# A change to a kernel

A Trainium2 kernel in raw Bass. Each change is traced through the code before it is run; then its result is given, and at the end why.

## The inputs

From the reference program:

~~~python
kernel_name = 'mk_xattn_seq_d4_seqx_r8_7bd52a'
~~~

The reference program's inputs, by name, type and shape:

~~~text
x: float32 [32, 56, 256]
ctx_2048: float32 [32, 1500, 256]
mask_Bx1xSxS2_ff0: float32 [32, 1, 56, 1500]
mask_BxS2_ik0: int32 [32, 1500]
L0_xattn_Wq: float32 [256, 256]
L0_xattn_bq: float32 [256]
L0_xattn_Wk: float32 [256, 64]
L0_xattn_bk: float32 [64]
L0_xattn_Wv: float32 [256, 64]
L0_xattn_bv: float32 [64]
L0_xattn_Wo: float32 [256, 256]
L0_xattn_bo: float32 [256]
L0_xattn_gamma: float32 [256]
L0_xattn_beta: float32 [256]
L1_xattn_ln1_w: float32 [256]
L1_xattn_ln1_b: float32 [256]
L1_xattn_ln2_w: float32 [256]
L1_xattn_ln2_b: float32 [256]
L1_xattn_maa_x: float32 [256]
L1_xattn_maa_w1: float32 [256, 160]
L1_xattn_maa_w2: float32 [5, 32, 256]
L1_xattn_maa_stack: float32 [5, 256]
L1_xattn_time_decay: float32 [256]
L1_xattn_decay_w1: float32 [256, 64]
L1_xattn_decay_w2: float32 [64, 256]
L1_xattn_faaaa: float32 [32, 8]
L1_xattn_Wr: float32 [256, 256]
L1_xattn_Wk: float32 [256, 256]
L1_xattn_Wv: float32 [256, 256]
L1_xattn_Wg: float32 [256, 256]
L1_xattn_Wo: float32 [256, 256]
L1_xattn_gn_w: float32 [256]
L1_xattn_gn_b: float32 [256]
L1_xattn_ffn_maa_k: float32 [256]
L1_xattn_ffn_maa_r: float32 [256]
L1_xattn_ffn_Wk: float32 [256, 256]
L1_xattn_ffn_Wr: float32 [256, 256]
L1_xattn_ffn_Wv: float32 [256, 256]
L2_xattn_q_w: float32 [256, 256]
L2_xattn_q_b: float32 [256]
L2_xattn_kv_w: float32 [256, 512]
L2_xattn_kv_b: float32 [512]
L2_xattn_out_w: float32 [256, 256]
L2_xattn_out_b: float32 [256]
L2_xattn_postnorm_w: float32 [256]
L2_xattn_mlp_w1: float32 [256, 1024]
L2_xattn_mlp_b1: float32 [1024]
L2_xattn_mlp_w2: float32 [1024, 256]
L2_xattn_mlp_b2: float32 [256]
L3_xattn_ln1_w: float32 [256]
L3_xattn_ln1_b: float32 [256]
L3_xattn_ln2_w: float32 [256]
L3_xattn_ln2_b: float32 [256]
L3_xattn_maa_x: float32 [256]
L3_xattn_maa_w1: float32 [256, 160]
L3_xattn_maa_w2: float32 [5, 32, 256]
L3_xattn_maa_stack: float32 [1, 5, 256]
L3_xattn_time_decay: float32 [256]
L3_xattn_td_w1: float32 [256, 64]
L3_xattn_td_w2: float32 [64, 256]
L3_xattn_u: float32 [32, 8, 1]
L3_xattn_Wr: float32 [256, 256]
L3_xattn_Wk: float32 [256, 256]
L3_xattn_Wv: float32 [256, 256]
L3_xattn_Wg: float32 [256, 256]
L3_xattn_Wo: float32 [256, 256]
L3_xattn_gn_w: float32 [256]
L3_xattn_gn_b: float32 [256]
L3_xattn_ffn_maa_k: float32 [256]
L3_xattn_ffn_maa_r: float32 [256]
L3_xattn_Wfk: float32 [256, 256]
L3_xattn_Wfr: float32 [256, 256]
L3_xattn_Wfv: float32 [256, 256]
~~~

## The kernel

This version passes the check below. Parts that the changes do not touch are left out, as marked.

~~~python
import numpy as np
from contextlib import ExitStack
import concourse.bass as bass
from concourse import mybir
from concourse.alu_op_type import AluOpType as ALU
F32 = mybir.dt.float32
BF16 = mybir.dt.bfloat16
I32 = mybir.dt.int32
ACT = mybir.ActivationFunctionType
AX_X = mybir.AxisListType.X
P = 128
B, L, E = 32, 56, 256
S = 1500
KC = E // P
T = B * L
PAIRS = B // 2
HALF = 64
NEG_BIG = -3.0e38
KVH, G, HD = 8, 4, 8
ST = 125
NT = S // ST
SC = 500
NC = S // SC
NJ = KVH // 2
QW = G * L
PW = 2 * QW
NR = NJ * PW // (2 * L)
K_PIECES = (0, 0, 0, 1, 1, 2)
Q_PIECES = (0, 1, 2, 0, 1, 0)
NS = len(K_PIECES)
SROWS = 16 * NS
MROWS = SROWS + 3
def natural(b):
    return HALF * (b % 2)
def wait_apart(eng, passed, which, value):
    eng.wait_ge(which, value)
    eng.sem_inc(passed, 1)
def clear(nc, sems):
    with nc.Block() as block:
        @block.gpsimd
        def _(pool):
            for s in sems:
                pool.sem_clear(s)
def layer0(nc, x_nat, a, passed):
    q_scr = nc.dram_tensor("q_scr", [NS, KVH * HD, B, 2, QW], BF16).ap()
    k_scr = nc.dram_tensor("k_scr", [2, NS, KVH * HD, S], BF16).ap()
    sems = []
    with ExitStack() as ctx:
        def sb(name, shape, dt=F32):
            return ctx.enter_context(nc.sbuf_tensor(name, shape, dt))
        def sem(name):
            sems.append(ctx.enter_context(nc.semaphore(name)))
            return sems[-1]
        ident = sb("ident", [P, P])
        identb = sb("identb", [P, P], BF16)
        wq = sb("wq", [P, KC, G, KVH * HD])
        bq = sb("bq", [KVH * HD, G])
        wkv = sb("wkv", [P, KC, P])
        bkv = sb("bkv", [P, 1])
        wo = sb("wo", [P, 2 * G, E])
        bo = sb("bo", [P, E])
# ... lines 62 to 68 stand in the diff
        ks = [sb(f"ks{i}", [MROWS, NJ, S], BF16) for i in range(2)]
        qs = [sb(f"qs{i}", [MROWS, NJ, 2, QW], BF16) for i in range(2)]
        vp = [sb(f"vp{i}", [ST, NT, KVH, 32]) for i in range(2)]
        mask = [sb(f"mask{i}", [2 * L, S]) for i in range(2)]
        probs = [sb(f"probs{i}", [ST, NJ, PW]) for i in range(2)]
        masked = sb("masked", [2 * L, 2, SC])
        part_max = sb("part_max", [2 * L, NR, NC])
        row_max = sb("row_max", [2 * L, NR])
        neg_rest = sb("neg_rest", [2 * L, NR])
        neg_piece = sb("neg_piece", [2 * L, 3, NR], BF16)
        neg_t = sb("neg_t", [3 * NR, 2 * L], BF16)
        mask_abs = sb("mask_abs", [2 * L, S], BF16)
        mask_sum = sb("mask_sum", [2 * L, 1])
        flag = sb("flag", [1, 2], I32)
        o_raw = sb("o_raw", [P, PW])
        den_inv = sb("den_inv", [P, PW])
# ... lines 85 to 186 stand in the diff
        vt_mm, vt_read, row_mm, row_read = map(sem, "vt_mm vt_read row_mm row_read".split())
        chain, neg_mm, negt_done = map(sem, "chain neg_mm negt_done".split())
        abs_done, flag_mm, flag_done = map(sem, "abs_done flag_mm flag_done".split())
        score_mm, probs_done, pv_mm, acc_read = map(sem, "score_mm probs_done pv_mm acc_read".split())
        den_mm, inv_done, norm_done, out_mm, x_done = map(sem, "den_mm inv_done norm_done out_mm x_done".split())
        STEP_ROWS = (2, 4, 4, 4, 5, 4, 4, 4, 4, 4, 5, 4)
        INV_PARTS = 4
        KV_STEPS, DEN_STEP, MID_STEP, TURN_STEPS, OUT_STEP, FLAG_STEP = (1, 2, 3), 4, 5, (6, 7, 8), 9, 10
        ROWS_BY = [sum(STEP_ROWS[:t + 1]) for t in range(NT)] + [NR * NC]
        CHAIN = 5
        q_view = q_scr.rearrange("s (q j) b h n -> b (s q) j h n", j=NJ)
        k_view = k_scr.rearrange("i s (q j) x -> i (s q) j x", j=NJ)
        def store_k(sp, par):
            for r in range(3):
                slots = [s for s in range(NS) if K_PIECES[s] == r]
                sp.dma_start(k_scr[par, slots[0]:slots[-1] + 1].rearrange("s d x -> d s x"),
                             k_piece[:, r:r + 1].to_broadcast([KVH * HD, len(slots), S])).then_inc(k_out, 16)
        ctx_view = a["ctx_t"].rearrange("b (c p) s -> b p c s", p=P)
        m_view = a["mask0"]
        def at(ap, b):
# ... lines 207 to 212 stand in the diff
                if prev:
                    wait_apart(sp, passed, score_mm, 24 * b)
                sp.wait_ge(k_out, 48 * (b + 2))
                sp.dma_start(ks[nx][0:SROWS], k_view[nx]).then_inc(k_in, 16)
                sp.dma_start(qs[nx][0:SROWS], q_view[bass.ds(b + 1, 1)].rearrange("o p j h n -> p (o j) h n"))\
                  .then_inc(q_in, 16)
# ... lines 219 to 239 stand in the diff
                if not isinstance(wait, int) or wait > 0:
                    pe.wait_ge(probs_done, wait)
                def products(with_mask):
                    for i in (2 * half, 2 * half + 1):
                        mm = pe.matmul(ps[0:ST, i, 0:PW], ks[par][:, i, t * ST:(t + 1) * ST],
                                       qs[par][:, i].rearrange("p h n -> p (h n)"), start=True, stop=not with_mask)
                        if with_mask:
                            mm = pe.matmul(ps[0:ST, i, 0:PW], mask[par][0:L, t * ST:(t + 1) * ST], mask_sel[:],
# ... lines 248 to 253 left out
        def pe_pv(pe, b, t, par, halves=(0, 1)):
            if t == 0 and 0 in halves:
                pe.wait_ge(vt_read, 3 * (b + 1))
                if not isinstance(b, int) or b > 0:
# ... lines 258 to 267 left out
        def pe_rows(pe, n, par, lo, hi):
            for u in range(lo, hi):
# ... lines 270 to 274 left out
                pe.matmul(ps[0:2 * L, FRONT[u % 2], 0:SC], qs[par][0:SROWS, j, h, gp * 2 * L:(gp + 1) * 2 * L],
                          ks[par][0:SROWS, j, c * SC:(c + 1) * SC], start=True, stop=True).then_inc(row_mm, 1)
        def pe_body(pe, b, par, prev, cur, front, front2, ctx3):
            nx = 1 - par
            if cur:
                wait_apart(pe, passed, flag_done, b + 1)
                masked_cur = pe.value_load(flag[0:1, par:par + 1], min_val=0, max_val=1)
            def turn_v(c):
# ... lines 283 to 286 left out
                else:
                    pe.wait_ge(kv_read, NC * (b + 3))
                pe.wait_ge(kv_read, NC * (b + 2))
# ... lines 290 to 295 left out
            if cur:
                wait_apart(pe, passed, chain, CHAIN * (b + 1))
                pe.transpose(ps[0:3 * NR, MISC, :].bitcast(BF16)[:, 0:2 * L], neg_piece[:].rearrange("p r n -> p (r n)"),
                             identb[0:2 * L, 0:2 * L]).then_inc(neg_mm, 1)
# ... lines 300 to 306 left out
            for t in range(1, NT):
# ... lines 308 to 328 left out
                if prev and t == DEN_STEP:
                    pe.wait_ge(acc_read, b)
                    if front2:
                        pe.wait_ge(kv_read, NC * (b + 3))
# ... lines 333 to 336 left out
                    pe.matmul(ps[:, MISC, 0:PW], den_sel[:], o_raw[:], start=True, stop=True).then_inc(den_mm, 1)
# ... lines 338 to 351 left out
                for _ in range(max(STEP_ROWS)):
                    row()
                if front and t == FLAG_STEP:
# ... lines 355 to 358 left out
                    wait_apart(pe, passed, abs_done, b + 2)
                    pe.matmul(ps[0:1, MISC, 0:1], mask_sum[0:L], ones[0:L], start=True, stop=True).then_inc(flag_mm, 1)
            if front:
                pe_rows(pe, b + 1, nx, ROWS_BY[NT - 1], ROWS_BY[NT])
        def act_scores(act, b, t):
            for i in range(2):
                act.wait_ge(score_mm, 24 * b + 2 * t + i + 1)
                wait = 12 * b + t - 1
                if not isinstance(wait, int) or wait > 0:
# ... lines 368 to 385 stand in the diff
                act.wait_ge(negt_done, b + 1)
                for r in range(3):
                    act.dma_start(qs[par][SROWS + r:SROWS + r + 1].rearrange("p j h n -> p (j h n)"),
                                  neg_t[r * NR:(r + 1) * NR, :]).then_inc(neg_in, 16)
            if prev:
                act.wait_ge(pv_mm, NT * b)
                act.wait_ge(norm_done, b)
                act.activation(o_raw[:], ps[:, ACC, 0:PW], ACT.Copy).then_inc(acc_read, 1)
            if cur:
                act_scores(act, b, 0)
            for t in range(1, NT):
                if cur:
                    act_scores(act, b, t)
                if front2 and t in KV_STEPS:
                    if cur and t == KV_STEPS[0]:
                        act.wait_ge(split_done, b + 1)
                        act.wait_ge(vt_mm, 3 * (b + 1))
                    kv_evacuate(act, b + 2, KV_STEPS.index(t), kv_t[par])
# ... lines 404 to 413 left out
        def dve_body(dve, b, par, prev, cur, front, front2, ctx3):
            nx = 1 - par
            def reduce_rows(step, then=None):
                for u in range(ROWS_BY[step - 1] if step else 0, ROWS_BY[step]):
                    r, c = divmod(u, NC)
                    wait_apart(dve, passed, row_mm, NR * NC * (b + 1) + u + 1)
# ... lines 420 to 425 left out
            if cur:
# ... lines 427 to 429 left out
                dve.tensor_copy(neg_t[:], ps[0:3 * NR, MISC, :].bitcast(BF16)[:, 0:2 * L]).then_inc(negt_done, 1)
# ... lines 431 to 433 left out
            for t in range(1, NT):
                inverses = iter(range(INV_PARTS) if prev and t == DEN_STEP + 1 else ())
                def invert():
                    i = next(inverses, None)
                    if i is not None:
# ... lines 439 to 442 left out
                        dve.reciprocal(den_inv[:, part], ps[:, MISC, part]).then_inc(inv_done, 1)
# ... lines 444 to 447 left out
                if front and t in TURN_STEPS:
# ... lines 449 to 452 left out
                    dve.tensor_copy(vp[nx][:, 4 * c:4 * c + 4, :, 0:HD],
                                    ps[0:ST, MISC, :].rearrange("p (t h) -> p t h", t=4)[:, :, HALF:P]
                                    .rearrange("p t (k d) -> p t k d", d=HD)).then_inc(vt_read, 1)
                if prev and t == OUT_STEP:
# ... lines 457 to 459 left out
                    rows = x_nat[first:first + L, bass.ds(tile, 1), :].rearrange("p o e -> p (o e)")
                    dve.tensor_tensor(rows, ps[first:first + L, MISC, 0:E], rows, ALU.add).then_inc(x_done, 1)
                if front and t == FLAG_STEP:
                    dve.wait_ge(flag_mm, b + 2)
                    dve.tensor_scalar(flag[0:1, nx:nx + 1], ps[0:1, MISC, 0:1], 0.0, None,
                                      ALU.is_gt).then_inc(flag_done, 1)
            if front:
                reduce_rows(NT)
                k = CHAIN * (b + 1)
                dve.wait_ge(row_read, NR * NC * (b + 2))
                if not isinstance(b, int) or b >= 0:
                    dve.wait_ge(neg_mm, b + 1)
                dve.tensor_reduce(row_max[:], part_max[:], AX_X, ALU.max).then_inc(chain, 1)
                dve.wait_ge(chain, k + 1)
                dve.tensor_scalar(neg_piece[:, 0], row_max[:], -1.0, None, ALU.mult).then_inc(chain, 1)
                dve.wait_ge(chain, k + 2)
                dve.scalar_tensor_tensor(neg_rest[:], row_max[:], -1.0, neg_piece[:, 0], ALU.mult,
                                         ALU.subtract).then_inc(chain, 1)
                dve.wait_ge(chain, k + 3)
# ... lines 479 to 490 stand in the diff
            if prev:
                pool.wait_ge(inv_done, INV_PARTS * b)
                pool.wait_ge(out_mm, b)
                pool.tensor_tensor(o_n[:], o_raw[:], den_inv[:], ALU.mult).then_inc(norm_done, 1)
        def all_bodies(eng, body):
            def one(b, par):
                known = isinstance(b, int)
                body(eng, b, par, not known or b >= 1, not known or 0 <= b < B, not known or b + 1 < B,
                     not known or b + 2 < B, not known or b + 3 < B)
            one(-1, 1)
            one(0, 0)
            with eng.Fori(1, B - 4, 2) as b:
                one(b, 1)
                one(b + 1, 0)
            for b in range(B - 3, B + 1):
                one(b, b % 2)
# ... lines 507 to 531 stand in the diff
                all_bodies(dve, dve_body)
# ... lines 533 to 539 stand in the diff
CP = CB // 2
N = CB * L
H, HS = 32, 8
MIX = (1, 0, 2, 3, 4)
VEC = ("ln1_w", "ln1_b", "ln2_w", "ln2_b", "maa_x", "m0", "m1", "m2", "m3", "m4", "td", "gn_w", "gn_b", "u",
       "fmk", "fmr")
LN_EPS = 1e-5
# ... lines 547 to 562 left out
def rwkv(nc, x_nat, a, tag, after_layer0, passed):
    sems = []
    with ExitStack() as ctx:
        def sb(name, shape, dt=F32):
            return ctx.enter_context(nc.sbuf_tensor(f"{tag}_{name}", shape, dt))
        def sem(name):
            sems.append(ctx.enter_context(nc.semaphore(f"{tag}_{name}")))
            return sems[-1]
        ident = sb("ident", [P, P])
# ... lines 572 to 576 left out
        wr, wk, wv, wg, wo, fk, fr, fv = [sb(n, [P, KC, E]) for n in "wr wk wv wg wo fk fr fv".split()]
# ... lines 578 to 622 left out
        kk = sb("kk", [P, KC, N + 8])
        r_th = sb("r_th", [P, 2, 2 * E])
        rv = sb("rv", [P, 2, 2 * E])
        ps = ctx.enter_context(nc.psum_tensor(f"ps_{tag}", [P, 8, 512], F32))
        made = {n: sem(n + "_made") for n in PRODUCTS}
        used = {n: sem(n + "_used") for n in PRODUCTS}
# ... lines 629 to 631 left out
        s = {n: sem(n) for n in names}
        order = product_order()
        bank = {}
        before = {}
# ... lines 636 to 650 left out
        with nc.Block() as block:
            @block.sync
            def _(sp):
                for dst, name in loads:
                    sp.dma_start(dst[:], a[name]).then_inc(s["loaded"], 16)
                sp.wait_ge(s["loaded"], 16 * len(loads))
            @block.tensor
            def _(pe):
                pe.wait_ge(s["loaded"], 16 * len(loads))
                pe.wait_ge(s["preset"], 6)
# ... lines 661 to 772 left out
            def _(act):
# ... lines 774 to 782 left out
                def chunk(c):
# ... lines 784 to 786 left out
                    for k in range(KC):
                        src = ps[:, bank["xt", k], :].rearrange("p (b l) -> p b l", l=HALF)[:, :, 0:L]
                        read("xt", c, k, by_batch(xn[:, k]), ACT.Identity, src, scale=v(k, "ln1_w"),
                             bias=v(k, "ln1_b")).then_inc(used["xt"], 1)
# ... lines 791 to 810 left out
                    for k in range(KC):
                        src = ps[:, bank["xt2", k], :].rearrange("p (b l) -> p b l", l=HALF)[:, :, 0:L]
                        read("xt2", c, k, by_batch(xn[:, k]), ACT.Identity, src, scale=v(k, "ln2_w"),
                             bias=v(k, "ln2_b")).then_inc(used["xt2"], 1)
# ... lines 815 to 822 left out
            def _(dve):
# ... lines 824 to 956 left out
            def _(pool):
                sets = [(eps[:, 0:1], LN_EPS), (eps[:, 1:2], 1e-6), (w[:], 0.0), (og[:, :, N:N + 8], 0.0),
# ... lines 959 to 987 left out
                        pool.tensor_tensor(kk[:, k, 0:N], relu[:, k], relu[:, k], ALU.mult).then_inc(s["kk"], 1)
# ... lines 989 to 994 left out
SQ = S // NQ
# ... lines 996 to 1004 left out
def latent_attention(nc, x_nat, y_nat, a, passed):
    mb_scr = nc.dram_tensor("mb_scr", [B, NQ, SQ], F32).ap()
    sems = []
    with ExitStack() as ctx:
        def sb(name, shape, dt=F32):
            return ctx.enter_context(nc.sbuf_tensor("c_" + name, shape, dt))
        def sem(name):
            sems.append(ctx.enter_context(nc.semaphore("c_" + name)))
            return sems[-1]
        ident = sb("ident", [P, P])
        identb = sb("identb", [P, P], BF16)
# ... lines 1016 to 1033 left out
        ps = ctx.enter_context(nc.psum_tensor("ps_c", [P, 8, 512], F32))
# ... lines 1035 to 1037 left out
        with ExitStack() as early:
            x_t = early.enter_context(nc.sbuf_tensor("c_x_t", [P, KC, T], F32))
            loaded, turned, copied, made, kept, neg, act_row, act_t, fl, bt, yb, mb_out = [
                sem("0_" + n)
                for n in "loaded turned copied made kept neg act_row act_t fl bt yb mb_out".split()]
            CW = T // 4
            G4 = PAIRS // 4
            UNITS = [(c, m) for c in range(4) for m in range(6)]
            with nc.Block() as block:
                @block.sync
                def _(sp):
                    for dst, name in loads:
                        sp.dma_start(dst[:], a[name]).then_inc(loaded, 16)
                    sp.wait_ge(neg, 1)
                    sp.dma_start(mb_scr.rearrange("b q s -> (b q) s"), mask_b[:]).then_inc(mb_out, 16)
                    sp.wait_ge(mb_out, 16)
                @block.tensor
                def _(pe):
                    pe.wait_ge(loaded, 16 * len(loads))
                    for c in range(4):
                        for k in range(KC):
                            for g in range(G4):
                                mm = pe.transpose(ps[:, 2 * c + k, g * P:(g + 1) * P],
                                                  x_nat[:, c * G4 + g, k * P:(k + 1) * P], ident[:])
                            mm.then_inc(turned, 1)
                    for n, (c, m) in enumerate(UNITS):
                        pe.wait_ge(copied, 2 * c + 2)
                        if n < 8:
                            pe.wait_ge(copied, n + 1)
                        else:
                            pe.wait_ge(kept, n - 7)
                        for k in range(KC):
                            w = q_w[:, k, m * P:(m + 1) * P] if m < 2 else kv_w[:, k, (m - 2) * P:(m - 1) * P]
                            mm = pe.matmul(ps[:, n % 8, 0:CW], w, x_t[:, k, c * CW:(c + 1) * CW],
                                           start=(k == 0), stop=(k == KC - 1))
                        mm.then_inc(made, 1)
                    pe.wait_ge(act_row, 1)
                    pe.wait_ge(kept, len(UNITS) - 7)
                    pe.transpose(ps[0:1, 0, 0:P], active[:], ident[:]).then_inc(act_t, 1)
                @block.scalar
                def _(act):
                    act.wait_ge(loaded, 16 * len(loads))
                    for c in range(4):
                        for k in range(KC):
                            act.wait_ge(turned, 2 * c + k + 1)
                            act.activation(x_t[:, k, c * CW:(c + 1) * CW].rearrange("p (b l) -> p b l", l=L),
                                           ps[:, 2 * c + k, :].rearrange("p (b l) -> p b l", l=HALF)[:, :, 0:L],
                                           ACT.Copy).then_inc(copied, 1)
                    for n, (c, m) in enumerate(UNITS):
                        act.wait_ge(made, n + 1)
                        if m < 2:
                            dst, bias = qt[:, m, c * CW:(c + 1) * CW], q_b[:, m:m + 1]
                        else:
                            dst, bias = kv_lat[:, m - 2, c * CW:(c + 1) * CW], kv_b[:, m - 2:m - 1]
                        act.activation(dst, ps[:, n % 8, 0:CW], ACT.Identity, bias=bias).then_inc(kept, 1)
                @block.vector
                def _(dve):
                    dve.wait_ge(loaded, 16 * len(loads))
                    dve.tensor_copy(identb[:], ident[:]).then_inc(bt, 1)
                    dve.tensor_scalar(mask_b[:], mask_i[:], 0.0, MASKED, ALU.is_equal, ALU.mult).then_inc(neg, 1)
                    dve.tensor_scalar(mask_a[:], mask_i[:], 0.0, None, ALU.not_equal).then_inc(fl, 1)
                    dve.wait_ge(fl, 1)
                    dve.tensor_reduce(active[:], mask_a[:], AX_X, ALU.max).then_inc(act_row, 1)
                    dve.tensor_scalar(bias_t[:], mask_ti[:], 0.0, MASKED, ALU.is_equal, ALU.mult).then_inc(bt, 1)
                    dve.tensor_tensor(y_nat[:], x_nat[:], out_b[:].unsqueeze(1).to_broadcast([P, PAIRS, E]),
                                      ALU.add).then_inc(yb, 1)
                    dve.wait_ge(act_t, 1)
                    active_q = ps[0:1, 0, 0:P].rearrange("o (b q) -> o b q", q=NQ)
                    for i, part in enumerate(PARTS):
                        dve.tensor_reduce(part_active[:, :, i], active_q[:, :, part[0]:part[-1] + 1], AX_X, ALU.max)\
                           .then_inc(fl, 1)
                    dve.wait_ge(fl, 1 + len(PARTS))
                    dve.tensor_copy(flags[:], part_active[:]).then_inc(fl, 1)
# ... lines 1111 to 1134 left out
        preset, neg_in = sem("preset"), sem("neg_in")
        ctx_in = [sem(f"ctx_in{i}") for i in range(2)]
# ... lines 1137 to 1139 left out
        kv_mm, kv_rd, vt_mm, vt_rd, row_mm, row_rd = map(sem, "kv_mm kv_rd vt_mm vt_rd row_mm row_rd".split())
# ... lines 1141 to 1146 left out
        ctx_view = a["ctx_t"].rearrange("b (c p) s -> b p c s", p=P)
# ... lines 1148 to 1198 left out
        def pe_body(pe, b, par, one, two, three):
# ... lines 1200 to 1206 left out
            def keys(i, part):
                n0 = b * NQ + part[0]
                with pe.If(flag[i]):
                    for q in part:
                        n = b * NQ + q
                        context, _ = arrived(pe, b, par, q, 0)
# ... lines 1213 to 1311 left out
        def act_body(act, b, par, one, two, three):
# ... lines 1313 to 1321 left out
            if one:
                for i, part in enumerate(PARTS):
                    with act.If(flag_of(act, b, i)):
                        if plus(b - 1):
                            act.wait_ge(sc_mm, KC * TILES * (b - 1))
                        for q in part:
                            for m in range(4):
                                act.wait_ge(kv_mm, 4 * (b * NQ + q) + m + 1)
                                dst = kt[par][:, m, q * SQ:(q + 1) * SQ] if m < KC else vt_q[:, m - KC]
# ... lines 1331 to 1348 left out
        def dve_body(dve, b, par, one, two, three):
# ... lines 1350 to 1353 left out
            def quarter(q):
# ... lines 1355 to 1360 left out
                _, mask_add = arrived(dve, b, par, q, 1)
# ... lines 1362 to 1451 left out
        with nc.Block() as block:
            @block.sync
            def _(sp):
                sp.wait_ge(preset, 4)
                load_last(sp, 0, 0)
                all_bodies(sp, sp_body, B - 2)
            @block.tensor
            def _(pe):
                pe.wait_ge(preset, 4)
                pe.sem_inc(out_mm, 1)
                all_bodies(pe, pe_body, B)
            @block.scalar
            def _(act):
                all_bodies(act, act_body, B)
            @block.vector
            def _(dve):
                dve.sem_inc(y_done, 1)
                all_bodies(dve, dve_body, B)
            @block.gpsimd
            def _(pool):
                sets = [(neg_row[:], 0.0), (ones3[:], 0.0), (ones3[0:3], 1.0), (ones_v[:], 1.0)]
                for n, (where, value) in enumerate(sets):
                    pool.memset(where, value).then_inc(preset, 1)
                    pool.wait_ge(preset, n + 1)
                pool.sem_inc(o_sem, O_STEPS)
                all_bodies(pool, pool_body, B)
        clear(nc, sems)
def mlp(nc, x_nat, y_nat, a):
    GM = 4
    NM = GM * P
    with ExitStack() as ctx:
        def sb(name, shape, dt=F32):
            return ctx.enter_context(nc.sbuf_tensor("m_" + name, shape, dt))
        ident = sb("ident", [P, P])
# ... lines 1486 to 1500 left out
        ps = ctx.enter_context(nc.psum_tensor("ps_m", [P, 8, 512], F32))
        sems = loaded, preset, squared, rms_set, rrms_set, based, normed, turned, yt_set, hid_mm, hid, out_mm, out_rd = [
            ctx.enter_context(nc.semaphore("m_" + n)) for n in
# ... lines 1504 to 1506 left out
        with nc.Block() as block:
            @block.sync
            def _(sp):
                for dst, name in loads:
                    sp.dma_start(dst[:], a[name]).then_inc(loaded, 16)
                sp.wait_ge(loaded, 16 * len(loads))
            @block.gpsimd
            def _(pool):
                pool.memset(eps[:], RMS_EPS).then_inc(preset, 1)
            @block.tensor
            def _(pe):
# ... lines 1518 to 1547 left out
            def _(act):
                act.wait_ge(loaded, 16 * len(loads))
                for g in range(PAIRS):
                    if g >= 2:
                        act.wait_ge(squared, g - 1)
                    act.activation(square[:, g % 2], y_nat[:, g], ACT.Square,
                                   accum_out=sum_sq[:, g:g + 1]).then_inc(squared, 1)
                act.wait_ge(preset, 1)
                act.wait_ge(squared, PAIRS)
                act.activation(rms[:], sum_sq[:], ACT.Sqrt, scale=1.0 / E, bias=eps[:]).then_inc(rms_set, 1)
                with act.Fori(0, PAIRS // GM) as c:
                    for k in range(KC):
                        act.wait_ge(turned, KC * c + k + 1)
                        act.activation(yt[:, k], ps[:, k], ACT.Identity, scale=norm_w[:, k:k + 1]).then_inc(yt_set, 1)
                    for m in range(FC):
                        act.wait_ge(hid_mm, FC * c + m + 1)
                        if m == 0:
                            act.wait_ge(out_mm, c + 1)
                        act.activation(h[:, m], ps[:, 2 + m % 4], ACT.Gelu_apprx_tanh,
                                       bias=b1[:, m:m + 1]).then_inc(hid, 1)
            @block.vector
            def _(dve):
                dve.wait_ge(loaded, 16 * len(loads))
                dve.tensor_tensor(x_nat[:], x_nat[:], b2[:].unsqueeze(1).to_broadcast([P, PAIRS, E]),
                                  ALU.add).then_inc(based, 1)
                dve.wait_ge(rms_set, 1)
                dve.reciprocal(rrms[:], rms[:]).then_inc(rrms_set, 1)
                dve.wait_ge(rrms_set, 1)
                dve.wait_ge(based, 1)
                def normalise(c, g):
                    if later(c):
                        dve.wait_ge(turned, KC * c)
                    tile = bass.ds(c * GM + g, 1)
                    dve.tensor_scalar(yn[:, g], y_nat[:, tile, :].rearrange("p o e -> p (o e)"), rrms[:, tile], None,
                                      ALU.mult).then_inc(normed, 1)
                def output_rows(c):
                    dve.wait_ge(out_mm, c + 2)
                    for i in range(2):
                        rows = x_nat[:, bass.ds(c * GM + 2 * i, 2), :].rearrange("p g e -> p (g e)")
                        dve.tensor_tensor(rows, ps[:, 6 + i], rows, ALU.add).then_inc(out_rd, 1)
                dve.sem_inc(out_rd, 2)
                for g in range(GM):
                    normalise(0, g)
                with dve.Fori(0, PAIRS // GM - 1) as c:
                    for g in range(GM):
                        normalise(c + 1, g)
                    output_rows(c)
                output_rows(PAIRS // GM - 1)
# ... lines 1596 to 1602 left out
def layout(i):
# ... lines 1604 to 1618 left out
    wo = np.zeros((NJ, 32, 2, G, E), np.float32)
# ... lines 1620 to 1628 left out
    d["mask_sel"] = np.tile(np.eye(L, dtype=np.float32), (1, 2 * G))
    for tag, src, n in (("b", "L1_xattn_", {"u": "faaaa", "dw1": "decay_w1", "dw2": "decay_w2", "fk": "ffn_Wk",
                                           "fr": "ffn_Wr", "fv": "ffn_Wv"}),
                        ("d", "L3_xattn_", {"u": "u", "dw1": "td_w1", "dw2": "td_w2", "fk": "Wfk", "fr": "Wfr",
                                           "fv": "Wfv"})):
# ... lines 1634 to 1664 left out
    d["st"] = c[:, 0:2].reshape(B, 2, KC, P).transpose(3, 1, 2, 0)
    d["s0"] = c[:, 2:2 + HS].reshape(B, KC, P, HS).transpose(2, 1, 3, 0)
    kv_w, kv_b = i["L2_xattn_kv_w"].reshape(E, E, 2), i["L2_xattn_kv_b"].reshape(E, 2)
    d["c_kv_w"] = rows_first(np.concatenate([kv_w[:, :, 0], kv_w[:, :, 1]], 1))
    d["c_kv_b"] = np.concatenate([kv_b[:, 0], kv_b[:, 1]]).reshape(4, P).T
    d["c_q_w"], d["c_q_b"] = rows_first(i["L2_xattn_q_w"]), i["L2_xattn_q_b"].reshape(KC, P).T
    d["c_out_w"], d["c_out_b"] = rows_first(i["L2_xattn_out_w"]), np.broadcast_to(i["L2_xattn_out_b"], (P, E))
    d["head_scale"] = np.kron(np.eye(8, dtype=np.float32), np.ones((HD2, 1), np.float32)) / np.float32(HD2)
    d["odd_mask"] = np.kron(np.tile(np.eye(2, dtype=np.float32), (4, 1)), np.ones((HD2, 1), np.float32))
    mask = i["mask_BxS2_ik0"]
    d["mask_q"] = mask.reshape(B * NQ, SQ)
    d["mask_t"] = mask.reshape(B, NT, ST).transpose(2, 0, 1)
    d["mlp_w1"], d["mlp_b1"] = rows_first(i["L2_xattn_mlp_w1"]), i["L2_xattn_mlp_b1"].reshape(FC, P).T
    d["mlp_w2"], d["mlp_b2"] = rows_first(i["L2_xattn_mlp_w2"]), np.broadcast_to(i["L2_xattn_mlp_b2"], (P, E))
    d["postnorm"] = i["L2_xattn_postnorm_w"].reshape(KC, P).T
    return d
def program(nc, a, out):
    with nc.sbuf_tensor("x_nat", [P, PAIRS, E], F32) as x_nat, nc.semaphore("stored") as stored, \
            nc.semaphore("passed") as passed:
        layer0(nc, x_nat, a, passed)
        rwkv(nc, x_nat, a, "b", True, passed)
        with nc.sbuf_tensor("y_nat", [P, PAIRS, E], F32) as y_nat:
            latent_attention(nc, x_nat, y_nat, a, passed)
            mlp(nc, x_nat, y_nat, a)
        rwkv(nc, x_nat, a, "d", False, passed)
        with nc.Block() as block:
            @block.sync
            def _(sp):
                for par in range(2):
                    sp.dma_start(out.rearrange("(g r) l e -> r l g e", r=2)[par],
                                 x_nat[HALF * par:HALF * par + L]).then_inc(stored, 16)
                sp.wait_ge(stored, 32)
def kernel(**inputs):
    import numpy as _np
    import concourse.bacc as _bacc
# ... lines 1700 to 1709 left out
    out = nc.dram_tensor("out_0", (B, L, E), F32, kind="ExternalOutput").ap()
# ... lines 1711 to 1713 left out
~~~

## The check

Each version is built for the chip and then run in the instruction-level simulator with its race detector on. The run must end, and the outputs must be finite and agree with the reference within bounds. A version can fail by a data race, a semaphore race, a deadlock, NaN or inf, wrong values, a read of memory that it has not written, or a refusal by the build. The simulator fills memory that was never written with NaN and refuses most reads of bytes that still belong to an earlier tile.

## Change 1, to the kernel above

~~~diff
--- before.py
+++ after.py
@@ -62,7 +62,7 @@
         den_sel = sb("den_sel", [P, P])
         mask_sel = sb("mask_sel", [L, PW])
         ones = sb("ones", [P, 1])
-        ctx_t = sb("ctx_t", [P, KC, T])
+        ctx_t = sb("ctx_t", [P, KC, S])
         kv_t = [sb(f"kv_t{i}", [P, S]) for i in range(2)]
         k_piece = sb("k_piece", [KVH * HD, 3, S], BF16)
         k_rest = sb("k_rest", [KVH * HD, S])
@@ -85,102 +85,6 @@
         o_n = sb("o_n", [P, PW])
         ps = ctx.enter_context(nc.psum_tensor("ps_a", [P, 8, 512], F32))
         FRONT, ACC, MISC = (4, 5), 6, 7
-        CH = 8
-        CW = CH * L
-        with ExitStack() as early:
-            q32 = early.enter_context(nc.sbuf_tensor("q32", [KVH * HD, CH, QW], F32))
-            qr = early.enter_context(nc.sbuf_tensor("qr", [KVH * HD, CH, QW], F32))
-            qp = [early.enter_context(nc.sbuf_tensor(f"qp{i}", [KVH * HD, 3, CH, QW], BF16)) for i in range(2)]
-            loaded = sem("a_loaded")
-            preset = sem("a_preset")
-            q_mm = sem("q_mm")
-            q_add = sem("q_add")
-            q_hi = sem("q_hi")
-            q_r1 = sem("q_r1")
-            q_mid = sem("q_mid")
-            q_lo = sem("q_lo")
-            q_out = [sem(f"q_out{i}") for i in range(2)]
-            x_bias = sem("x_bias")
-            zero_out = sem("zero_out")
-            def half(h):
-                return slice(h * KVH * HD // 2, (h + 1) * KVH * HD // 2)
-            LOADS = 11
-            with nc.Block() as block:
-                @block.sync
-                def _(sp):
-                    for dst, src in ((ctx_t, a["x_t"].rearrange("(c p) t -> p c t", p=P)),
-                                     (wq, a["wq"]), (bq, a["bq"])):
-                        sp.dma_start(dst[:], src).then_inc(loaded, 16)
-                    for dst, src in ((ident, a["ident"]), (wkv, a["wkv"]), (bkv, a["bkv"]),
-                                     (wo, a["wo"]), (bo, a["bo"]), (den_sel, a["den_sel"]),
-                                     (mask_sel, a["mask_sel"]), (x_nat, a["x_nat"])):
-                        sp.dma_start(dst[:], src).then_inc(loaded, 16)
-                    sp.wait_ge(preset, 2)
-                    for s in range(NS):
-                        for h in range(2):
-                            sp.dma_start(q_scr[s, half(h), :, 1 - h, :],
-                                         qs[0][half(h), 0, 0:1, :].to_broadcast([KVH * HD // 2, B, QW]))\
-                              .then_inc(zero_out, 16)
-                    for c in range(B // CH):
-                        sp.wait_ge(q_lo, c + 1)
-                        for s, r in enumerate(Q_PIECES):
-                            for h in range(2):
-                                sp.dma_start(q_scr[s, half(h), c * CH:(c + 1) * CH, h, :], qp[c % 2][half(h), r])\
-                                  .then_inc(q_out[c % 2], 16)
-                    for i in range(2):
-                        sp.wait_ge(q_out[i], 16 * 2 * NS * (B // CH // 2))
-                    sp.wait_ge(zero_out, 16 * 2 * NS)
-                @block.gpsimd
-                def _(pool):
-                    sets = [(ones[:], 1.0)]
-                    for i in range(2):
-                        sets += [(qs[i][:], 0.0), (ks[i][SROWS:MROWS], 1.0), (vp[i][:], 0.0),
-                                 (vp[i][:, :, :, HD:HD + 1], 1.0)]
-                    for n, (where, value) in enumerate(sets):
-                        pool.memset(where, value).then_inc(preset, 1)
-                        pool.wait_ge(preset, n + 1)
-                @block.tensor
-                def _(pe):
-                    pe.wait_ge(loaded, 16 * LOADS)
-                    for c in range(B // CH):
-                        for g in range(G):
-                            if c >= 1:
-                                pe.wait_ge(q_add, G * (c - 1) + g + 1)
-                            for k in range(KC):
-                                mm = pe.matmul(ps[0:KVH * HD, g, 0:CW], wq[:, k, g, :],
-                                               ctx_t[:, k, c * CW:(c + 1) * CW], start=(k == 0), stop=(k == KC - 1))
-                            mm.then_inc(q_mm, 1)
-                @block.vector
-                def _(dve):
-                    dve.wait_ge(loaded, 16 * LOADS)
-                    for c in range(B // CH):
-                        for g in range(G):
-                            dve.wait_ge(q_mm, G * c + g + 1)
-                            if c >= 1:
-                                dve.wait_ge(q_hi, c)
-                                dve.wait_ge(q_r1, c)
-                            dve.tensor_scalar(q32[:, :, g * L:(g + 1) * L],
-                                              ps[0:KVH * HD, g, 0:CW].rearrange("p (b l) -> p b l", l=L),
-                                              bq[:, g:g + 1], float(HD) ** -0.5, ALU.add, ALU.mult).then_inc(q_add, 1)
-                        dve.wait_ge(q_hi, c + 1)
-                        if c >= 1:
-                            dve.wait_ge(q_lo, c)
-                        dve.tensor_tensor(qr[:], q32[:], qp[c % 2][:, 0], ALU.subtract).then_inc(q_r1, 1)
-                        dve.wait_ge(q_mid, c + 1)
-                        dve.tensor_tensor(qp[c % 2][:, 2], qr[:], qp[c % 2][:, 1], ALU.subtract).then_inc(q_lo, 1)
-                    dve.tensor_copy(identb[:], ident[:]).then_inc(x_bias, 1)
-                    dve.tensor_tensor(x_nat[:], x_nat[:], bo[:].unsqueeze(1).to_broadcast([P, PAIRS, E]),
-                                      ALU.add).then_inc(x_bias, 1)
-                    dve.wait_ge(x_bias, 2)
-                @block.scalar
-                def _(act):
-                    for c in range(B // CH):
-                        act.wait_ge(q_add, G * (c + 1))
-                        if c >= 2:
-                            act.wait_ge(q_out[c % 2], 32 * NS * (c // 2))
-                        act.activation(qp[c % 2][:, 0], q32[:], ACT.Copy).then_inc(q_hi, 1)
-                        act.wait_ge(q_r1, c + 1)
-                        act.activation(qp[c % 2][:, 1], qr[:], ACT.Copy).then_inc(q_mid, 1)
         ctx_in, mask_in, k_in, q_in, neg_in, k_out = map(sem, "ctx_in mask_in k_in q_in neg_in k_out".split())
         kv_mm, kv_read, split_done, rest_done, hi_done, mid_done = map(
             sem, "kv_mm kv_read split_done rest_done hi_done mid_done".split())
@@ -207,6 +111,157 @@
             return ap[b] if isinstance(b, int) else ap[bass.ds(b, 1)].rearrange("o p s -> (o p) s")
         def at4(ap, b):
             return ap[b] if isinstance(b, int) else ap[bass.ds(b, 1)].rearrange("o p c s -> p (o c) s")
+        def kv_chunk(pe, n, c):
+            if c == 0:
+                pe.wait_ge(ctx_in, 16 * (n + 1))
+            if not isinstance(n, int) or n + c > 0:
+                pe.wait_ge(kv_read, NC * n + c)
+            for k in range(KC):
+                mm = pe.matmul(ps[:, MISC, 0:SC], wkv[:, k], ctx_t[:, k, c * SC:(c + 1) * SC],
+                               start=(k == 0), stop=(k == KC - 1))
+            mm.then_inc(kv_mm, 1)
+        def kv_evacuate(act, n, c, to):
+            act.wait_ge(kv_mm, NC * n + c + 1)
+            act.activation(to[:, c * SC:(c + 1) * SC], ps[:, MISC, 0:SC], ACT.Identity, bias=bkv[:])\
+               .then_inc(kv_read, 1)
+        def round_high(act, n, kk):
+            act.wait_ge(kv_read, NC * (n + 1))
+            if not isinstance(n, int) or n > 0:
+                act.wait_ge(k_out, 48 * n)
+            act.activation(k_piece[:, 0], kk, ACT.Copy).then_inc(hi_done, 1)
+        def round_middle(act, n):
+            act.wait_ge(rest_done, n + 1)
+            act.activation(k_piece[:, 1], k_rest[:], ACT.Copy).then_inc(mid_done, 1)
+        def split_k(pool, n, kk):
+            pool.wait_ge(kv_read, NC * (n + 1))
+            pool.wait_ge(hi_done, n + 1)
+            pool.tensor_tensor(k_rest[:], kk, k_piece[:, 0], ALU.subtract).then_inc(rest_done, 1)
+            pool.wait_ge(mid_done, n + 1)
+            pool.tensor_tensor(k_piece[:, 2], k_rest[:], k_piece[:, 1], ALU.subtract).then_inc(split_done, 1)
+        CH = 4
+        CW = CH * L
+        with ExitStack() as early:
+            x_t = early.enter_context(nc.sbuf_tensor("x_t", [P, KC, T], F32))
+            q32 = [early.enter_context(nc.sbuf_tensor(f"q32_{i}", [KVH * HD, CH, QW], F32)) for i in range(2)]
+            qr = [early.enter_context(nc.sbuf_tensor(f"qr{i}", [KVH * HD, CH, QW], F32)) for i in range(2)]
+            qp = [k_place[0:KVH * HD].rearrange("p j s -> p (j s)")[:, 0:3 * CH * 2 * QW]
+                  .rearrange("p (r b h n) -> p r b h n", r=3, b=CH, h=2) for k_place in ks]
+            qp.append(early.enter_context(nc.sbuf_tensor("qp2", [KVH * HD, 3, CH, 2, QW], BF16))[:])
+            loaded = sem("a_loaded")
+            preset = sem("a_preset")
+            q_mm = sem("q_mm")
+            q_add = sem("q_add")
+            q_hi = sem("q_hi")
+            q_r1 = sem("q_r1")
+            q_mid = sem("q_mid")
+            q_lo = sem("q_lo")
+            q_out = [sem(f"q_out{i}") for i in range(3)]
+            x_bias = sem("x_bias")
+            kv_loaded = sem("kv_loaded")
+            zeroed = sem("zeroed")
+            late_loaded = sem("late_loaded")
+            def half(h):
+                return slice(h * KVH * HD // 2, (h + 1) * KVH * HD // 2)
+            HEADS = [(h, half(h)) for h in range(2)]
+            LATE_LOADS = 6
+            CHUNKS = B // CH
+            with nc.Block() as block:
+                @block.sync
+                def _(sp):
+                    for dst, src in ((wkv, a["wkv"]), (bkv, a["bkv"])):
+                        sp.dma_start(dst[:], src).then_inc(kv_loaded, 16)
+                    sp.dma_start(ctx_t[:], ctx_view[0]).then_inc(ctx_in, 16)
+                    for dst, src in ((x_t, a["x_t"].rearrange("(c p) t -> p c t", p=P)),
+                                     (wq, a["wq"]), (bq, a["bq"])):
+                        sp.dma_start(dst[:], src).then_inc(loaded, 16)
+                    sp.wait_ge(kv_mm, NC)
+                    sp.dma_start(ctx_t[:], ctx_view[1]).then_inc(ctx_in, 16)
+                    for dst, src in ((ident, a["ident"]), (bo, a["bo"]), (x_nat, a["x_nat"]),
+                                     (wo, a["wo"]), (den_sel, a["den_sel"]), (mask_sel, a["mask_sel"])):
+                        sp.dma_start(dst[:], src).then_inc(late_loaded, 16)
+                    sp.wait_ge(split_done, 1)
+                    store_k(sp, 0)
+                    for c in range(CHUNKS):
+                        sp.wait_ge(q_lo, 2 * (c + 1))
+                        for s, r in enumerate(Q_PIECES):
+                            sp.dma_start(q_scr[s, :, c * CH:(c + 1) * CH], qp[c % 3][:, r]).then_inc(q_out[c % 3], 16)
+                    for i in range(3):
+                        sp.wait_ge(q_out[i], 16 * NS * len(range(i, CHUNKS, 3)))
+                @block.gpsimd
+                def _(pool):
+                    for q in qp:
+                        pool.memset(q[:], 0.0).then_inc(zeroed, 1)
+                    split_k(pool, 0, kv_t[0][0:KVH * HD])
+                    pool.wait_ge(split_done, 1)
+                    for c in range(CHUNKS):
+                        pool.wait_ge(q_mid, 2 * (c + 1))
+                        for h, on in HEADS:
+                            pool.tensor_tensor(qp[c % 3][on, 2, :, h], qr[c % 2][on], qp[c % 3][on, 1, :, h],
+                                               ALU.subtract).then_inc(q_lo, 1)
+                @block.tensor
+                def _(pe):
+                    pe.wait_ge(kv_loaded, 32)
+                    for c in range(NC):
+                        kv_chunk(pe, 0, c)
+                    pe.wait_ge(loaded, 48)
+                    for c in range(CHUNKS):
+                        for g in range(G):
+                            if c >= 1:
+                                pe.wait_ge(q_add, G * (c - 1) + g + 1)
+                            for k in range(KC):
+                                mm = pe.matmul(ps[0:KVH * HD, g, 0:CW], wq[:, k, g, :],
+                                               x_t[:, k, c * CW:(c + 1) * CW], start=(k == 0), stop=(k == KC - 1))
+                            mm.then_inc(q_mm, 1)
+                @block.vector
+                def _(dve):
+                    sets = [(ones[:], 1.0)]
+                    for i in range(2):
+                        sets += [(qs[i][:], 0.0), (ks[i][SROWS:MROWS], 1.0), (vp[i][:], 0.0),
+                                 (vp[i][:, :, :, HD:HD + 1], 1.0)]
+                    for n, (where, value) in enumerate(sets):
+                        dve.memset(where, value).then_inc(preset, 1)
+                        dve.wait_ge(preset, n + 1)
+                    dve.wait_ge(loaded, 48)
+                    for c in range(CHUNKS):
+                        for g in range(G):
+                            dve.wait_ge(q_mm, G * c + g + 1)
+                            if c >= 2:
+                                dve.wait_ge(q_hi, 2 * (c - 1))
+                                dve.wait_ge(q_r1, 2 * (c - 1))
+                            dve.tensor_scalar(q32[c % 2][:, :, g * L:(g + 1) * L],
+                                              ps[0:KVH * HD, g, 0:CW].rearrange("p (b l) -> p b l", l=L),
+                                              bq[:, g:g + 1], float(HD) ** -0.5, ALU.add, ALU.mult).then_inc(q_add, 1)
+                        if c == CHUNKS // 2:
+                            dve.wait_ge(late_loaded, 16 * LATE_LOADS)
+                            dve.tensor_copy(identb[:], ident[:]).then_inc(x_bias, 1)
+                            dve.tensor_tensor(x_nat[:], x_nat[:], bo[:].unsqueeze(1).to_broadcast([P, PAIRS, E]),
+                                              ALU.add).then_inc(x_bias, 1)
+                        dve.wait_ge(q_hi, 2 * (c + 1))
+                        if c >= 2:
+                            dve.wait_ge(q_lo, 2 * (c - 1))
+                        for h, on in HEADS:
+                            dve.tensor_tensor(qr[c % 2][on], q32[c % 2][on], qp[c % 3][on, 0, :, h],
+                                              ALU.subtract).then_inc(q_r1, 1)
+                    dve.wait_ge(x_bias, 2)
+                @block.scalar
+                def _(act):
+                    def round_q_middle(c):
+                        act.wait_ge(q_r1, 2 * (c + 1))
+                        for h, on in HEADS:
+                            act.activation(qp[c % 3][on, 1, :, h], qr[c % 2][on], ACT.Copy).then_inc(q_mid, 1)
+                    act.wait_ge(kv_loaded, 32)
+                    for c in range(NC):
+                        kv_evacuate(act, 0, c, kv_t[0])
+                    round_high(act, 0, kv_t[0][0:KVH * HD])
+                    round_middle(act, 0)
+                    act.wait_ge(zeroed, len(qp))
+                    for c in range(CHUNKS):
+                        act.wait_ge(q_add, G * (c + 1))
+                        if c >= 3:
+                            act.wait_ge(q_out[c % 3], 16 * NS * (c // 3))
+                        for h, on in HEADS:
+                            act.activation(qp[c % 3][on, 0, :, h], q32[c % 2][on], ACT.Copy).then_inc(q_hi, 1)
+                        round_q_middle(c)
         def sp_body(sp, b, par, prev, cur, front, front2, ctx3):
             nx = 1 - par
             if front:
@@ -219,21 +274,12 @@
                 sp.dma_start(mask[nx][:], at(m_view, b + 1)).then_inc(mask_in, 16)
             if ctx3:
                 sp.wait_ge(kv_mm, NC * (b + 3))
-                sp.dma_start(ctx_t[:, :, 0:S], at4(ctx_view, b + 3)).then_inc(ctx_in, 16)
+                sp.dma_start(ctx_t[:], at4(ctx_view, b + 3)).then_inc(ctx_in, 16)
             if front2:
                 wait_apart(sp, passed, split_done, b + 3)
                 if not isinstance(b, int) or b >= 0:
                     sp.wait_ge(k_in, 16 * (b + 1))
                 store_k(sp, par)
-        def kv_chunk(pe, n, c):
-            if c == 0:
-                pe.wait_ge(ctx_in, 16 * (n + 1))
-            if not isinstance(n, int) or n + c > 0:
-                pe.wait_ge(kv_read, NC * n + c)
-            for k in range(KC):
-                mm = pe.matmul(ps[:, MISC, 0:SC], wkv[:, k], ctx_t[:, k, c * SC:(c + 1) * SC],
-                               start=(k == 0), stop=(k == KC - 1))
-            mm.then_inc(kv_mm, 1)
         def pe_scores(pe, b, t, par, any_mask, halves=(0, 1)):
             for half in halves:
                 wait = 24 * b + 2 * (t - 1) + half + 1
@@ -368,18 +414,6 @@
                     act.wait_ge(pv_mm, wait)
                 act.activation(probs[t % 2][:, 2 * i:2 * i + 2, :], ps[0:ST, 2 * i:2 * i + 2, 0:PW],
                                ACT.Exp).then_inc(probs_done, 1)
-        def kv_evacuate(act, n, c, to):
-            act.wait_ge(kv_mm, NC * n + c + 1)
-            act.activation(to[:, c * SC:(c + 1) * SC], ps[:, MISC, 0:SC], ACT.Identity, bias=bkv[:])\
-               .then_inc(kv_read, 1)
-        def round_high(act, n, kk):
-            act.wait_ge(kv_read, NC * (n + 1))
-            if not isinstance(n, int) or n > 0:
-                act.wait_ge(k_out, 48 * n)
-            act.activation(k_piece[:, 0], kk, ACT.Copy).then_inc(hi_done, 1)
-        def round_middle(act, n):
-            act.wait_ge(rest_done, n + 1)
-            act.activation(k_piece[:, 1], k_rest[:], ACT.Copy).then_inc(mid_done, 1)
         def act_body(act, b, par, prev, cur, front, front2, ctx3):
             nx = 1 - par
             if cur:
@@ -479,12 +513,6 @@
                 dve.tensor_copy(neg_piece[:, 1], neg_rest[:]).then_inc(chain, 1)
                 dve.wait_ge(chain, k + 4)
                 dve.tensor_tensor(neg_piece[:, 2], neg_rest[:], neg_piece[:, 1], ALU.subtract).then_inc(chain, 1)
-        def split_k(pool, n, kk):
-            pool.wait_ge(kv_read, NC * (n + 1))
-            pool.wait_ge(hi_done, n + 1)
-            pool.tensor_tensor(k_rest[:], kk, k_piece[:, 0], ALU.subtract).then_inc(rest_done, 1)
-            pool.wait_ge(mid_done, n + 1)
-            pool.tensor_tensor(k_piece[:, 2], k_rest[:], k_piece[:, 1], ALU.subtract).then_inc(split_done, 1)
         def pool_body(pool, b, par, prev, cur, front, front2, ctx3):
             if front2:
                 split_k(pool, b + 2, kv_t[par][0:KVH * HD])
@@ -507,25 +535,14 @@
         with nc.Block() as block:
             @block.sync
             def _(sp):
-                sp.dma_start(ctx_t[:, :, 0:S], ctx_view[0]).then_inc(ctx_in, 16)
-                sp.wait_ge(kv_mm, NC)
-                sp.dma_start(ctx_t[:, :, 0:S], ctx_view[1]).then_inc(ctx_in, 16)
-                sp.wait_ge(split_done, 1)
-                store_k(sp, 0)
                 all_bodies(sp, sp_body)
                 sp.wait_ge(k_out, 48 * B)
             @block.tensor
             def _(pe):
                 pe.sem_inc(out_mm, 1)
-                for c in range(NC):
-                    kv_chunk(pe, 0, c)
                 all_bodies(pe, pe_body)
             @block.scalar
             def _(act):
-                for c in range(NC):
-                    kv_evacuate(act, 0, c, kv_t[0])
-                round_high(act, 0, kv_t[0][0:KVH * HD])
-                round_middle(act, 0)
                 all_bodies(act, act_body)
             @block.vector
             def _(dve):
@@ -533,7 +550,6 @@
             @block.gpsimd
             def _(pool):
                 pool.sem_inc(norm_done, 1)
-                split_k(pool, 0, kv_t[0][0:KVH * HD])
                 all_bodies(pool, pool_body)
         clear(nc, sems)
 CB = 8
~~~

### Trace

1. The hunks in order.
   - `ctx_t` shrinks from `[P, KC, T]` to `[P, KC, S]`.
   - The old early block goes, with `zero_out`, `LOADS` and `CH = 8`.
   - The kv and split helpers move up. A new early block has `CH = 4`, `x_t`, two each of `q32` and `qr`, and three `qp`, two of them views of `ks`. New semaphores are `kv_loaded`, `zeroed`, `late_loaded` and a third `q_out`. Work on batch 0's keys moves in, the presets go to DVE, and the last q piece goes to Pool.
   - `sp_body` loads the whole `ctx_t`, and old copies of the helpers go.
   - The second block loses its prologue for batch 0 on SP, PE, ACT and Pool.

2. Shapes. T = 1792, S = 1500, QW = 224, CHUNKS = 8, CW = 224. Each q product fills 224 fp32 columns of one bank, 896 of 2048 bytes. The widest `kv_chunk` slice ends at 1500, exactly the new `ctx_t`. The projection now reads `x_t[:, k, c * CW:(c + 1) * CW]`, ending at 1792. A `qp` view takes 3·4·2·224 = 5376 elements of the 6000 in a `ks` row.

3. Space, in bytes per partition. `x_nat` 16384; constants through `ones` without `ctx_t` 15384; `ctx_t` 12000; `kv_t` 12000; `k_piece` 9000; `k_rest` 6000; `ks` 24000; `qs` 7168; `vp` 24576; `mask` 12000; `probs` 14336; `masked` 4000; small row tensors 640; `mask_abs` 3000; `mask_sum` and `flag` 12; three output tensors 5376. That is 165876. Early: 14336 + 7168 + 7168 + 10752 = 39424. The total is 205300, against about 208 KiB (212992) usable per the Trainium skill's SBUF page. Padding of some forty tensors to 32 bytes costs at most about 1.3 KB. It fits.

4. Do the presets collide with the q views? DVE writes `ks[i][SROWS:MROWS]`, partitions 96 to 98. The views hold partitions 0 to 63. Disjoint. Each preset is followed by `dve.wait_ge(preset, n + 1)`, so the ones column of `vp` lands after its zeros.

5. Batch 0's keys. SP loads `wkv` and `bkv` on `kv_loaded`; PE and ACT both wait for 32, the full sum of both DMAs. PE chunk 0 waits `ctx_in` 16; chunks 1 and 2 wait `kv_read` 1 and 2 before reusing bank 7. ACT waits `kv_mm` 1, 2, 3. SP overwrites `ctx_t` only after `kv_mm` 3. ACT then waits `kv_read` 3 and writes piece 0; Pool waits `hi_done` 1, ACT `rest_done` 1, Pool `mid_done` 1, SP `split_done` 1 before `store_k(sp, 0)`. No cycle arises, since Pool's three memsets ahead of it wait for nothing.

6. Who zeroes the other head halves, now that `zero_out` is gone? `pool.memset(q[:], 0.0)` covers each full `qp`. The tensor writes touch only partitions 0–31 with h = 0 and 32–63 with h = 1. The DMA stores both h, so each opposite half goes out as zero. The order is memsets, `zeroed` 3 on ACT, `q_hi`, `q_r1`, `q_mid`, Pool, `q_lo`, SP. Pool's own piece-2 write overlaps its memset, but `q_mid` already follows `zeroed` 3, so no same-engine gap remains between Q7 cores. The memset operand has four free dims, and the skill's SBUF page gives a 4-D layout beside the channel count; it is also contiguous.

7. First trip, c = 0. PE fills banks 0–3 and `q_mm` reaches 4. DVE drains each to `q32[0]`, `q_add` 4. ACT writes piece 0 twice, `q_hi` 2. DVE waits 2 and subtracts into `qr[0]`, `q_r1` 2. ACT writes piece 1, `q_mid` 2; Pool writes piece 2, `q_lo` 2; SP stores six pieces. All operands of each half start at the same partition, 0 or 32, so no VectorE instruction has its two inputs in different quadrants.

8. c = 2 reuses `q32[0]` and `qr[0]`. DVE waits `q_hi` 2 and `q_r1` 2 before `q32`, covering ACT's and its own c = 0 reads. It waits `q_lo` 2 before `qr`; that means Pool has read `qr[0]`, and ACT's reads came before `q_mid` 2. Both halves are counted. PE's reuse of bank g at c = 1 waits `q_add` g + 1, after DVE's read of that bank.

9. c = 3 reuses `qp[0]`. ACT waits `q_out[0]` 96, the six c = 0 stores. Those followed `q_lo` 2, hence also DVE's piece-0 read and Pool's piece-1 read. Could c = 3's stores fill that count early? They need `q_lo` 8, which needs ACT past this wait. At c = 6 it is 192. The last c = 7 waits `q_out[1]` 192, after c = 1 and c = 4. The closing waits are 288, 288 and 192, for 3, 3 and 2 chunks.

10. Could the late loads stall DVE? At c = 4 DVE waits 96 on `late_loaded`; SP issues six loads after `kv_mm` 3 only, ahead of every `q_lo` wait. They include `ident`, `bo` and `x_nat`, which are what DVE reads here. `wo`, `den_sel` and `mask_sel` are counted in the same 96, and their readers are in the second block. The final `x_bias` 2 stands before DVE leaves.

11. Does the second block meet a half-used `ks`? At b = −1 SP writes `ks[0][0:96]` and `qs[0][0:96]`. SP itself has passed all `q_out` waits, so the DMA reads of the views have ended and `q_scr` has landed. The engines' accesses to the views precede those stores through step 6's chain. `sp.wait_ge(k_out, 48)` covers `store_k(0)`. Rows 64–95, never written as q views, are filled by this load before a matmul reads them. DVE's memset of `qs` meets `q_in`'s DMA only across the block boundary, and DVE also fed every `q_lo` SP waited for after finishing its presets.

12. Carried counts. The PE wait on `ctx_in` for n = 1 is 32. The next load, batch 2, waits `kv_mm` 6. `kv_chunk(1, 0)` waits `kv_read` 3, all reached. `round_high(1)` waits `k_out` 48 before `k_piece` is overwritten, and `split_done` 2 is awaited before the second `store_k`. The starting `sem_inc` lines of `out_mm` and `norm_done` remain. The removed prologue has the same calls in the first block, once each.

13. Weighing. No fault was met. The riskiest new access is the q staging inside `ks`, rewritten every third chunk and then reloaded as keys; `act.wait_ge(q_out[c % 3], 16 * NS * (c // 3))` and SP's closing `q_out` waits close it. Values stay the same arithmetic as before. What remains is a builder rule on the five-dimensional memset, or a space detail. The forecast is a pass.

Verdict before the run: it passes the check (chance of passing: 86 in 100).

### Result

The version passed the check.

## Why change 1 passed

A near version failed with a semaphore race:

~~~text
SemaphoreRace: SP (I-60) increments semaphore 133:a_loaded from 48 to 64 and is not ordered after DVE (I-289)'s wait for it >= 48, which can be met by SP (I-55) (incremented it to 16), SP (I-56) (incremented it to 32), SP (I-57) (incremented it to 48) and also by SP (I-56) (incremented it to 32), SP (I-57) (incremented it to 48) and this update: on hardware the wait may pass after either.
~~~

From that version to this one (the hunks that bear on the fault; 5 others are left out):

~~~diff
--- before.py
+++ after.py
@@ -154,11 +156,13 @@
             q_mid = sem("q_mid")
             q_lo = sem("q_lo")
-            q_out = [sem(f"q_out{i}") for i in range(2)]
+            q_out = [sem(f"q_out{i}") for i in range(3)]
             x_bias = sem("x_bias")
             kv_loaded = sem("kv_loaded")
+            zeroed = sem("zeroed")
+            late_loaded = sem("late_loaded")
             def half(h):
                 return slice(h * KVH * HD // 2, (h + 1) * KVH * HD // 2)
             HEADS = [(h, half(h)) for h in range(2)]
-            LOADS = 9
+            LATE_LOADS = 6
             CHUNKS = B // CH
             with nc.Block() as block:
@@ -175,5 +179,5 @@
                     for dst, src in ((ident, a["ident"]), (bo, a["bo"]), (x_nat, a["x_nat"]),
                                      (wo, a["wo"]), (den_sel, a["den_sel"]), (mask_sel, a["mask_sel"])):
-                        sp.dma_start(dst[:], src).then_inc(loaded, 16)
+                        sp.dma_start(dst[:], src).then_inc(late_loaded, 16)
                     sp.wait_ge(split_done, 1)
                     store_k(sp, 0)
@@ -216,24 +215,32 @@
                 @block.vector
                 def _(dve):
+                    sets = [(ones[:], 1.0)]
+                    for i in range(2):
+                        sets += [(qs[i][:], 0.0), (ks[i][SROWS:MROWS], 1.0), (vp[i][:], 0.0),
+                                 (vp[i][:, :, :, HD:HD + 1], 1.0)]
+                    for n, (where, value) in enumerate(sets):
+                        dve.memset(where, value).then_inc(preset, 1)
+                        dve.wait_ge(preset, n + 1)
                     dve.wait_ge(loaded, 48)
                     for c in range(CHUNKS):
                         for g in range(G):
                             dve.wait_ge(q_mm, G * c + g + 1)
-                            if c >= 1:
-                                dve.wait_ge(q_hi, 2 * c)
-                                dve.wait_ge(q_r1, 2 * c)
-                            dve.tensor_scalar(q32[:, :, g * L:(g + 1) * L],
+                            if c >= 2:
+                                dve.wait_ge(q_hi, 2 * (c - 1))
+                                dve.wait_ge(q_r1, 2 * (c - 1))
+                            dve.tensor_scalar(q32[c % 2][:, :, g * L:(g + 1) * L],
                                               ps[0:KVH * HD, g, 0:CW].rearrange("p (b l) -> p b l", l=L),
                                               bq[:, g:g + 1], float(HD) ** -0.5, ALU.add, ALU.mult).then_inc(q_add, 1)
+                        if c == CHUNKS // 2:
+                            dve.wait_ge(late_loaded, 16 * LATE_LOADS)
+                            dve.tensor_copy(identb[:], ident[:]).then_inc(x_bias, 1)
+                            dve.tensor_tensor(x_nat[:], x_nat[:], bo[:].unsqueeze(1).to_broadcast([P, PAIRS, E]),
+                                              ALU.add).then_inc(x_bias, 1)
                         dve.wait_ge(q_hi, 2 * (c + 1))
                         if c >= 2:
                             dve.wait_ge(q_lo, 2 * (c - 1))
                         for h, on in HEADS:
-                            dve.tensor_tensor(qr[c % 2][on], q32[on], qp[c % 2][on, 0, :, h],
+                            dve.tensor_tensor(qr[c % 2][on], q32[c % 2][on], qp[c % 3][on, 0, :, h],
                                               ALU.subtract).then_inc(q_r1, 1)
-                    dve.wait_ge(loaded, 16 * LOADS)
-                    dve.tensor_copy(identb[:], ident[:]).then_inc(x_bias, 1)
-                    dve.tensor_tensor(x_nat[:], x_nat[:], bo[:].unsqueeze(1).to_broadcast([P, PAIRS, E]),
-                                      ALU.add).then_inc(x_bias, 1)
                     dve.wait_ge(x_bias, 2)
                 @block.scalar
~~~

The place where this could most easily have broken is the count on `loaded`. PE and DVE start the q projection at `loaded` 48, without waiting for the six late loads. SP issues those loads after `sp.wait_ge(kv_mm, NC)`. The first three chunks of key products set that count, and PE issues them before its own `loaded` wait. So nothing makes SP issue the late loads after the readers' wait.

In the passing version the late loads use `.then_inc(late_loaded, 16)`. `loaded` therefore gets only three DMAs and ends at 48, so only the full total meets the wait. The same holds for `late_loaded`: six DMAs give 96, which is what `16 * LATE_LOADS` asks for.

The near version put the six loads on `loaded` and let DVE wait first for 48, then for `16 * LOADS`, or 144. The message names the wait for 48: SP (I-60) goes from 48 to 64 unordered with DVE (I-289)'s wait, so a late load could stand in for one of `x_t`, `wq`, `bq`. The rule comes from the message. The Trainium skill's DMA page supports it: DMAs finish independently, and two in flight on one semaphore can fill each other's count.

The q staging in `ks` is held by the `q_out[c % 3]` waits, each reached only by earlier stores of that slot.

On a chip. No chip run of this version is shown, and a pass in the simulator leaves that open.

The trace in hindsight. Steps 6 to 11 carry the forecast: zeroing, slot reuse, and the return of `ks` to keys, all with ordered counts. The space sum of 205300 bytes and the q_out totals of 288, 288 and 192 recount correctly. Step 10 counts `late_loaded` at 96 but never asks whether `loaded` can pass 48, the one risk the near run exposes; its reasons are incomplete there. The result settles the open doubts of step 13: the builder took the memset on the rearranged `ks` view, and the space fits. Step 12's `kv_chunk` and `round_high` calls for batch 1 rest on left-out lines.

To carry over. When a change lets a reader start after only some of the loads, check that no other increment on the awaited semaphore can stand in for one of that count. A semaphore of their own for the loads issued in between, as `late_loaded` is here, rules that out.
